# A change to a kernel

A Trainium2 kernel in raw Bass. Each change is traced through the code before it is run; then its result is given, and at the end why.

## The inputs

The reference program's inputs, by name, type and shape:

~~~text
x: float32 [32, 128, 128]
cond_64: float32 [32, 64]
mask_BxS_bf1: bool [32, 128]
L0_cond_wt: float32 [8, 128]
L0_cond_wg: float32 [8, 64]
L0_cond_w_gate: float32 [8, 128, 64]
L0_cond_w_up: float32 [8, 128, 64]
L0_cond_w_down: float32 [8, 64, 128]
L0_cond_sw_gate: float32 [128, 128]
L0_cond_sw_up: float32 [128, 128]
L0_cond_sw_down: float32 [128, 128]
L0_attn_W_qkv: float32 [128, 384]
L0_attn_b_qkv: float32 [384]
L0_attn_ln_w: float32 [128]
L0_attn_ln_b: float32 [128]
L0_cond2_g_norm: float32 [128]
L0_cond2_Wq: float32 [128, 1024]
L0_cond2_Wkv: float32 [128, 128]
L0_cond2_q_scale: float32 [64]
L0_cond2_k_scale: float32 [64]
L0_cond2_null_attn_bias: float32 [16]
L0_cond2_w0: float32 [1, 128]
L0_cond2_b0: float32 [128]
L0_cond2_g0: float32 [128]
L0_cond2_w1: float32 [128, 128]
L0_cond2_b1: float32 [128]
L0_cond2_g1: float32 [128]
L0_cond2_w2: float32 [128, 16]
L0_cond2_b2: float32 [16]
L0_cond2_Wout: float32 [1024, 128]
L0_cond2_g_out: float32 [128]
L0_ffn_w1_w: float32 [512, 128]
L0_ffn_w1_s: float32 [512]
L0_ffn_w2_w: float32 [512, 128]
L0_ffn_w2_s: float32 [512]
L0_ffn_h1_w: float32 [512, 512]
L0_ffn_h1_s: float32 [512]
L0_ffn_h2_w: float32 [512, 512]
L0_ffn_h2_s: float32 [512]
L0_ffn_w3_w: float32 [128, 512]
L0_ffn_w3_s: float32 [128]
~~~

## The kernel

This version passes the check below. Parts that the changes do not touch are left out, as marked.

~~~python
import concourse.bass as bass
from concourse import mybir
from contextlib import ExitStack
B, S, D = 32, 128, 128
GB = 4
NG = B // GB
GT = GB * S
E, EM = 8, 64
NC_ = E * EM // 128
NX = NC_ + 1
HEADS, DH = 16, 64
NP = HEADS // 2
NK = S + 1
HID = 512
NO = HID // 128
SPAN = 32
LN_EPS = 1e-5
BIG = 1e30
SCALE = 8.0
ORDER = {
    "pe": """
        rw.0 sim.0 exp.0 sim.1 exp.1-2 sim.2 exp.3 sim.3 exp.4 down.0 PT.0 sim.4 zT.0 PT.1 sim.5 qkv.0 l1.0 PT.2
# ... lines 23 to 29 stand in the diff
        PT.4 ex.6 PT.5 ex.7 l2.2 PV.1 PT.6 l2.3 ex.8 PT.7 ex.9 PV.2 ex.10 l3.0 PV.3 PT.8 l3.1 ex.11 PT.9 l3.2-3
        xnT.0 PT.10 ex.12 q.0 PV.4 q.1 ex.13 PT.11 q.2 ex.14 q.3 PT.12 ex.15 q.4-7 PV.5 PT.13-15 kT.0 PV.6-7
    """,
    "dve": """
        rw.0 xl.0 ln3.0 rwl.0 sim.0 exp.0 sim.1 exp.1-2 max.0 sim.2 exp.3 max.1-2 inv.0 sim.3 exp.4 zT.0 inv.1
# ... lines 35 to 41 stand in the diff
        pn.8-9 bias.14 ln2.0 pn.10-11 bias.15 pn.12-14 bias+.0 kv.0 pn.15 bias+.1-3 qn.0-3
    """,
    "sp": """
        rw.0 l4.0 maskn.0
    """,
}
def parsed(text):
    items = []
    for item in text.split():
        step, ks = item.split(".")
        first, *last = ks.split("-")
# ... lines 53 to 59 stand in the diff
SHIFT = {"A": 1, "B": 0, "C": -1}
USES = {"rw": "M", "exp": "MMM", "down": "M", "qkv": "MMM", "scores": "M", "mix": "M", "xnT": "M",
        "kv": "M", "q": "M", "ssq": "", "kT": "M", "sim": "SS", "PT": "T", "PV": "T", "zT": "M",
        "l1": "MM", "l2": "M", "l3": "M", "l4": "M"}
BANKS = {"M": 3, "S": 2, "T": 2}
def uses(step, k):
    if step == "qs":
        return "S" if k == 0 else ""
    return "MM" if (step, k) == ("exp", NX - 1) else USES.get(step, "")
def stages_of(it):
    return [s for s in "ABC" if 0 <= it + SHIFT[s] < NG]
def bank_plan():
    last, plan = {}, {}
    for it in range(-1, NG + 1):
        active, turn, here = stages_of(it), {r: 0 for r in BANKS}, {}
        for step, k in ORDER["pe"]:
            for n, ring in enumerate(uses(step, k)):
                bank = (ring, turn[ring] % BANKS[ring])
                turn[ring] += 1
                if STAGE[step] not in active:
                    continue
                here[step, k, n] = (bank, last.get(bank), it)
                last[bank] = (step, k, n, it)
        plan[it] = {u: (bank, before and (*before[:3], it - before[3])) for u, (bank, before, _) in here.items()}
    return plan
PLAN = bank_plan()
def layer_kernel(nc, a, out):
# ... lines 87 to 89 left out
    with ctx:
        def sb(name, shape, dt=fp32):
            return ctx.enter_context(nc.sbuf_tensor("sb_" + name, shape, dt))
        def sem(name):
            return ctx.enter_context(nc.semaphore("s_" + name))
        class Signal:
            def __init__(self, name, per_group):
                self.sem, self.per = sem(name), per_group
            def at(self, g, n):
                return max(g * self.per + n, 0)
        xg, xh, xl = sb("xg", [128, GT]), sb("xh", [128, GT], f32r), sb("xl", [128, GT], f32r)
        xs = sb("xs", [128, GB, D])
        x1 = sb("x1", [128, 3, GB, D])
        wgu = [sb("wgu" + n, [128, 2, NX * 128], f32r) for n in "hl"]
        wd = sb("wd", [128, NX, D])
        wqkv, wq2, wkv2, w12 = ([sb(name + n, [128, size], f32r) for n in "hl"]
                                for name, size in (("wqkv", 3 * D), ("wq2", HEADS * DH), ("wkv2", 2 * DH), ("w12", 2 * HID)))
        wout = sb("wout", [128, NP, D])
        h1, h2, w3 = sb("h1", [128, NO, HID]), sb("h2", [128, NO, HID]), sb("w3", [128, NO, D])
        wt, wgT, condT = sb("wt", [128, E]), sb("wgT", [64, E]), sb("condT", [64, B])
        pw1, pw2, pb2 = sb("pw1", [128, 128]), sb("pw2", [128, HEADS]), sb("pb2", [HEADS, 1])
        NCOL = 4 * NO + 8
        cols = sb("cols", [128, NCOL])
        w1s, w2s, h1s, h2s = (cols[:, NO * i:NO * i + NO] for i in range(4))
        bq, bk, gnorm, gout, qsc, ksc, nkey, nval = (cols[:, 4 * NO + i:4 * NO + i + 1] for i in range(8))
        NROW = 9 * 128 + 2 * DH + HEADS
        rows = sb("rows", [128, NROW])
        lnw, lnb, bv, w3s, pw0, pb0, pg0, pb1, pg1 = (rows[:, 128 * i:128 * i + 128] for i in range(9))
        nkey_r, nval_r = rows[:, 1152:1152 + DH], rows[:, 1152 + DH:1152 + 2 * DH]
        nbias = rows[:, 1152 + 2 * DH:NROW]
# ... lines 120 to 126 stand in the diff
        mhalf = sb("mhalf", [128, 16])
        route = sb("route", [128, B * E])[:]
        rg = sb("rg", [128, GB * E])
        wTh, wTl = sb("wTh", [E, GT], f32r), sb("wTl", [E, GT], f32r)
        bias0 = sb("bias0", [128, HEADS, S])
        biasm = sb("biasm", [128, HEADS, NK])
        maskn = sb("maskn", [128, GB, S])
        gs = sb("gs", [128, 2, GT])
        hT = sb("hT", [128, NX, GT])
        yT, xnT = ([sb(name + n, [128, GT], f32r) for n in "hl"] for name in ("yT", "xnT"))
        qT, kT = hT[:, 0], hT[:, 1]
        v1, st = (gs[:, n].rearrange("p (b d) -> p b d", b=GB) for n in range(2))
        sq = hT[:, 0:2]
        ksq = hT[:, 2, 0:GB * DH].rearrange("p (b d) -> p b d", b=GB)
        kd = hT[:, 2].rearrange("p (b n d) -> p b n d", b=GB, n=2)
        kv, n1 = (hT[:, n].rearrange("p (b d) -> p b d", b=GB) for n in (3, 4))
        bs = sb("bs", [128, 3, GB, 6])
        mv = sb("mv", [128, 3, GB, 2])
        ve = sb("ve", [128, 3, GB])
        idle = sb("idle", [128, 1])
        rstd = sb("rstd", [128, 3, GB])
        qs = sb("qs", [128, NP, GT])
        vs = sb("vs", [128, GB, DH])
        ss, rk = sb("ss", [128, GB]), sb("rk", [128, GB])
        qss, rq = sb("qss", [128, GB * HEADS]), sb("rq", [128, GB * HEADS])
        kbd = sb("kbd", [128, GB, 2, NK])
        sm = sb("sm", [128, HEADS, NK])
        nmx, den, rden = sb("nmx", [128, HEADS]), sb("den", [128, HEADS]), sb("rden", [128, HEADS])
        pT, oT = sb("pT", [128, HEADS, S]), sb("oT", [128, NP, S])
# ... lines 156 to 158 left out
        xT = qs[:].rearrange("p c t -> p (c t)")
# ... lines 160 to 163 left out
        prev = hB[0:HEADS, 2, 0:2 * S]
        cg = hB[0:64, 3, 0:B * E]
        r1 = [hB[:, 1, 64 + B * i:64 + B * (i + 1)] for i in range(6)]
        turned_bias = sm[:, :, 0:S]
# ... lines 168 to 182 left out
        toeplitz = nc.dram_tensor("toeplitz", (HEADS, 2 * S), fp32, kind="Internal").ap()
# ... lines 184 to 187 left out
        pa, pd, pp, pg = sem("pro_act"), sem("pro_dve"), sem("pro_pe"), sem("pro_pool")
        x_loaded, xs_loaded = Signal("x_loaded", 16), Signal("xs_loaded", 16)
        xb_ready = Signal("xb_ready", 1)
        x1_in_b, x1_in_c = Signal("x1_in_b", 1), Signal("x1_in_c", 1)
        own_x = Signal("own_x", 4)
        rw_taken, rw_psum, rw_turned = Signal("rw_taken", 1), Signal("rw_psum", 1), Signal("rw_turned", 1)
        expert_psum = Signal("expert_psum", 3 * NX - 1)
        x_high, x_low, w_high, w_low = Signal("x_high", 1), Signal("x_low", 1), sem("w_high"), sem("w_low")
        rw_low = Signal("rw_low", 1)
        gate_copied = Signal("gate_copied", NX)
        leaked = Signal("leaked", NX)
        upped = Signal("upped", NC_)
        hidden = Signal("hidden", NX)
        parts_high, parts_low = {n: sem("high_" + n) for n in parts}, {n: sem("low_" + n) for n in parts}
        y_low, xn_low, z_low = Signal("y_low", 1), Signal("xn_low", 1), Signal("z_low", 1)
        y_psum, y_copied = Signal("y_psum", 1), Signal("y_copied", 1)
        qkv_psum, qk_copied, v_ready = Signal("qkv_psum", 3), Signal("qk_copied", 2), Signal("v_ready", 1)
        scores_psum, banded = Signal("scores_psum", 1), Signal("banded", 1)
        mix_psum = Signal("mix_psum", 1)
        mixed = Signal("mixed", 1)
        n2_ready, xn_psum, xn_copied = Signal("n2_ready", 1), Signal("xn_psum", 1), Signal("xn_copied", 1)
        ln_var = {s: Signal("var_" + s, n) for s, n in (("x", 2), ("z", 1))}
        ln_eps = {s: Signal("eps_" + s, n) for s, n in (("x", 2), ("z", 1))}
        ln_rstd = {s: Signal("rstd_" + s, n) for s, n in (("x", 2), ("z", 1))}
        kv_psum, kv_copied, v_shifted = Signal("kv_psum", 1), Signal("kv_copied", 1), Signal("v_shifted", 1)
# ... lines 213 to 219 stand in the diff
        pt_psum = Signal("pt_psum", GB * 4)
        pt_copied = Signal("pt_copied", GB * 4)
        rden_ready, p_normed = Signal("rden_ready", GB * 4), Signal("p_normed", GB * 4)
        pv_psum, ot_copied = Signal("pv_psum", GB * 2), Signal("ot_copied", GB * 2)
        z_psum, n3_ready = Signal("z_psum", GB * 2), Signal("n3_ready", 1)
        zT_psum, zT_copied = Signal("zT_psum", 1), Signal("zT_copied", 1)
        l1_psum, silued, l1_ready = Signal("l1_psum", 2 * NO), Signal("silued", NO), Signal("l1_ready", NO)
        l2_psum, l2_ready = Signal("l2_psum", NO), Signal("l2_ready", NO)
        l3_psum, l3_ready = Signal("l3_psum", NO), Signal("l3_ready", NO)
        l4_psum, scaled, out_ready = Signal("l4_psum", 1), Signal("scaled", 1), Signal("out_ready", 1)
        stored = sem("stored")
        DRAINED = {}
        for c in range(NX):
            DRAINED |= {("exp", c, 0): (gate_copied, c + 1), ("exp", c, 2): (hidden, c + 1),
                        ("exp", c, 1): (upped, c + 1) if c < NC_ else (hidden, c + 1)}
        DRAINED |= {("rw", 0, 0): (rw_low, 1), ("down", 0, 0): (y_low, 1),
                    ("qkv", 0, 0): (qk_copied, 1), ("qkv", 0, 1): (qk_copied, 2), ("qkv", 0, 2): (v_ready, 1), ("scores", 0, 0): (banded, 1), ("mix", 0, 0): (mixed, 1),
                    ("xnT", 0, 0): (xn_low, 1), ("kv", 0, 0): (kv_copied, 1), ("qs", 0, 0): (ssq_copied, 1),
                    ("kT", 0, 0): (kT_copied, 1), ("zT", 0, 0): (z_low, 1), ("l4", 0, 0): (scaled, 1)}
        DRAINED |= {("q", c, 0): (q_copied, c + 1) for c in range(NP)}
        DRAINED |= {("sim", p // 2, p % 2): (biased, p + 1) for p in range(GB * NP)}
        DRAINED |= {("PT", n, 0): (pt_copied, n + 1) for n in range(4 * GB)}
        DRAINED |= {("PV", n, 0): (ot_copied, n + 1) for n in range(2 * GB)}
        for o in range(NO):
            DRAINED |= {("l1", o, 0): (silued, o + 1), ("l1", o, 1): (l1_ready, o + 1),
                        ("l2", o, 0): (l2_ready, o + 1), ("l3", o, 0): (l3_ready, o + 1)}
        def bank(it, step, k, n=0):
            return banks[PLAN[it][step, k, n][0]]
        def drained_before(it, step, k, n=0):
# ... lines 249 to 252 left out
            return signal, (SHIFT[STAGE[before[0]]] - before[3]) * signal.per + count
        def iterations(order, steps):
            def body(it):
                for step, k in order:
                    if STAGE[step] in stages_of(it):
                        steps[step](it, it + SHIFT[STAGE[step]], k)
# ... lines 259 to 262 left out
        def _(sp):
# ... lines 264 to 281 left out
            sp.dma_start(turned_bias, bass.AP(tensor=toeplitz.tensor, offset=0,
                                        ap=[[1, 128], [2 * S, HEADS], [1, S]])).then_inc(s_toepl, 16)
# ... lines 284 to 304 left out
            iterations(ORDER["sp"], {"rw": load_x, "maskn": load_mask, "l4": store})
            sp.wait_ge(stored, 16 * NG)
        @block.gpsimd
        def _(pool):
            pool.memset(ident[:], 0.0)
# ... lines 310 to 317 left out
            pool.iota(pi[:], [[0, 1]], base=S - 1, channel_multiplier=-1).then_inc(const, 1)
            pool.wait_ge(const, 1)
            pool.affine_select(ident[:], ident[:], [[-1, 128]], ALU.not_equal, 1.0, base=0, channel_multiplier=1)
            pool.affine_select(flip, flip, [[1, 128]], ALU.not_equal, 1.0, base=1 - S, channel_multiplier=1)
# ... lines 322 to 325 left out
            for e in range(E):
                pool.memset(prank[:, e:e + 1], float(E - e))
# ... lines 328 to 331 left out
            def power(out_, var, base, add, gate):
                pool.wait_ge(pd, gate)
                pool.tensor_scalar(prs[:, 0:1], var, add, 1.0, ALU.add, ALU.mult).then_inc(pg, 1)
# ... lines 335 to 360 left out
            def q_norm(it, g, k):
                pool.wait_ge(ssq_copied.sem, ssq_copied.at(g, 1))
                cut = slice(k * HEADS, (k + 1) * HEADS)
                pool.tensor_tensor(rq[:, cut], qss[:, cut], mhalf[:], ALU.pow).then_inc(q_rnorm.sem, 1)
            def bias(it, g, j):
# ... lines 366 to 368 left out
                pool.tensor_tensor(biasm[:, heads, 1:NK], bias0[:, heads],
                                   maskn[:, j // 4].unsqueeze(1).broadcast_to([128, 4, S]), ALU.add)\
                    .then_inc(bias_ready.sem, 1)
            def p_norm(it, g, j):
                heads = slice(j % 4 * 4, j % 4 * 4 + 4)
                pool.wait_ge(rden_ready.sem, rden_ready.at(g, j + 1))
                pool.tensor_tensor(sm[:, heads, 1:NK], sm[:, heads, 1:NK],
                                   rden[:, heads].unsqueeze(2).broadcast_to([128, 4, S]), ALU.mult)\
                    .then_inc(p_normed.sem, 1)
            iterations(ORDER["pool"], {"xb": add_lnb, "ln1": ln1, "ln2": ln2, "kv": k_norm, "qn": q_norm,
# ... lines 379 to 381 left out
        def _(act):
            for n in range(2):
# ... lines 384 to 386 left out
                act.activation(ph[2], banks["S", 0][:, 0:128], ACT.Copy).then_inc(pa, 1)
            act.wait_ge(pp, 4)
            act.wait_ge(load["pb2"], 16)
            act.activation(prev[:, 0:S], banks["S", 1][0:HEADS, 0:S], ACT.Identity, bias=pb2[:]).then_inc(pa, 1)
# ... lines 391 to 403 left out
            def expert(it, g, c):
# ... lines 405 to 409 left out
                act.activation(gs[:, c % 2], bank(it, "exp", c, 0)[:], ACT.Copy).then_inc(gate_copied.sem, 1)
# ... lines 411 to 414 left out
            def rw_copy(it, g, k):
                act.wait_ge(rw_psum.sem, rw_psum.at(g, 1))
                act.wait_ge(expert_psum.sem, expert_psum.at(g, 0))
                act.activation(wTh[:], bank(it, "rw", 0)[0:E], ACT.Copy).then_inc(rw_turned.sem, 1)
            def y_copy(it, g, k):
                act.wait_ge(y_psum.sem, y_psum.at(g, 1))
                act.wait_ge(qkv_psum.sem, qkv_psum.at(g, 0))
                act.activation(yT[0][:], bank(it, "down", 0)[:], ACT.Copy).then_inc(y_copied.sem, 1)
            def qk(it, g, k):
                for n, (dst, b) in enumerate(((qT, bq), (kT, bk))):
                    act.wait_ge(qkv_psum.sem, qkv_psum.at(g, n + 1))
                    act.wait_ge(scores_psum.sem, scores_psum.at(g, 0))
                    act.activation(dst, bank(it, "qkv", 0, n)[:], ACT.Identity, bias=b).then_inc(qk_copied.sem, 1)
            def xn(it, g, k):
# ... lines 429 to 431 left out
                act.activation(xnT[0][:], bank(it, "xnT", 0)[:], ACT.Copy, scale=gnorm).then_inc(xn_copied.sem, 1)
            def q_tile(it, g, c):
                act.wait_ge(q_psum.sem, q_psum.at(g, c + 1))
                act.wait_ge(ssq_psum.sem, ssq_psum.at(g, max(c - 1, 0)))
                act.activation(sq[:, c % 2], bank(it, "q", c)[:], ACT.Square).then_inc(q_squared.sem, 1)
            def kT_copy(it, g, k):
                act.wait_ge(kT_psum.sem, kT_psum.at(g, 1))
                act.wait_ge(sim_psum.sem, sim_psum.at(g, 0))
                src = bank(it, "kT", 0)[:].rearrange("p (b s) -> p b s", b=GB)
# ... lines 441 to 443 left out
            def exp(it, g, j):
# ... lines 445 to 448 left out
            def pt_copy(it, g, j):
# ... lines 450 to 452 left out
                act.activation(pT[:, heads].rearrange("p h s -> p (h s)"), bank(it, "PT", j)[:], ACT.Copy)\
                    .then_inc(pt_copied.sem, 1)
            def ot_copy(it, g, n):
# ... lines 456 to 458 left out
                act.activation(oT[:, pairs].rearrange("p c s -> p (c s)"), bank(it, "PV", n)[:],
                               ACT.Identity, bias=nval).then_inc(ot_copied.sem, 1)
            def zT_copy(it, g, k):
                act.wait_ge(zT_psum.sem, zT_psum.at(g, 1))
                act.wait_ge(l1_psum.sem, l1_psum.at(g, 0))
                act.activation(zT[0][:], bank(it, "zT", 0)[:], ACT.Copy, scale=gout).then_inc(zT_copied.sem, 1)
            def silu(it, g, o):
                act.wait_ge(l1_psum.sem, l1_psum.at(g, 2 * o + 1))
                act.wait_ge(l1_ready.sem, l1_ready.at(g, max(o - 1, 0)))
                act.activation(al[:, o % 2], bank(it, "l1", o, 0)[:], ACT.Silu, scale=w1s[:, o:o + 1])\
                    .then_inc(silued.sem, 1)
            def gelu2(it, g, o):
                act.wait_ge(l2_psum.sem, l2_psum.at(g, o + 1))
                act.wait_ge(l3_psum.sem, l3_psum.at(g, 0))
                act.activation(hB[:, o], bank(it, "l2", o)[:], ACT.Gelu, scale=h1s[:, o:o + 1]).then_inc(l2_ready.sem, 1)
            def gelu3(it, g, o):
                act.wait_ge(l3_psum.sem, l3_psum.at(g, o + 1))
                act.wait_ge(l2_psum.sem, l2_psum.at(g, NO))
                act.activation(hA[:, o], bank(it, "l3", o)[:], ACT.Gelu, scale=h2s[:, o:o + 1]).then_inc(l3_ready.sem, 1)
            act.wait_ge(load["cols"], 16)
            iterations(ORDER["act"], {"xh": x_split, "rw": rw_copy, "exp": expert, "down": y_copy, "qkv": qk,
                                           "xnT": xn, "q": q_tile, "kT": kT_copy,
                             "ex": exp, "PT": pt_copy, "PV": ot_copy, "zT": zT_copy,
                             "l1": silu, "l2": gelu2, "l3": gelu3})
        @block.vector
        def _(dve):
            done = [0]
            def link(ins):
                done[0] += 1
                ins.then_inc(pd, 1)
                dve.wait_ge(pd, done[0])
            def te(t):
# ... lines 491 to 499 stand in the diff
            link(dve.scalar_tensor_tensor(ph[3], pw0, pos[:], pb0, ALU.mult, ALU.add))
            link(dve.bn_stats(pst[:], ph[3]))
            link(dve.bn_aggr(pmv[:], pst[:]))
            dve.wait_ge(load["condT"], 16)
            dve.wait_ge(load["wgT"], 16)
            link(dve.tensor_tensor(cg.rearrange("p (b e) -> p b e", e=E), condT[:].unsqueeze(2).broadcast_to([64, B, E]),
                                   wgT[:].unsqueeze(1).broadcast_to([64, B, E]), ALU.mult))
            dve.wait_ge(pg, 2)
            link(dve.tensor_scalar(ph[0], ph[3], pmv[:, 0:1], prs[:, 1:2], ALU.subtract, ALU.mult))
            link(dve.tensor_tensor(ph[0], ph[0], pg0, ALU.mult))
            dve.wait_ge(pp, 2)
            link(dve.tensor_tensor(ph[3], banks["S", 1][:, 0:128], pb1, ALU.add))
            link(dve.bn_stats(pst[:], ph[3]))
            link(dve.bn_aggr(pmv[:], pst[:]))
            dve.wait_ge(pg, 4)
            link(dve.tensor_scalar(ph[0], ph[3], pmv[:, 0:1], prs[:, 1:2], ALU.subtract, ALU.mult))
            link(dve.tensor_tensor(ph[0], ph[0], pg1, ALU.mult))
            link(dve.tensor_tensor(nks, nkey_r, nkey_r, ALU.mult))
            link(dve.tensor_reduce(nkr[:, 0:1], nks, AX, ALU.add))
            dve.wait_ge(load["cols"], 16)
            link(dve.tensor_scalar(nkr[:, 1:2], nkr[:, 0:1], 1e-24, None, ALU.max))
            link(dve.tensor_copy(nkr[:, 0:1], nkey))
            dve.wait_ge(pg, 5)
            for b in range(GB):
                for n in range(2):
                    half = slice(64 * n, 64 * n + 64)
                    ins = dve.tensor_scalar(kbd[half, b, n, 0:1], nkr[half, 0:1], nkr[half, 2:3], ksc[half],
                                            ALU.mult, ALU.mult)
# ... lines 528 to 532 left out
            link(dve.tensor_scalar(lgt, banks["M", 0][:, 0:B * E], 0.5, None, ALU.mult))
# ... lines 534 to 538 left out
            link(dve.tensor_tensor(te(rt[2]), te(rt[1]), over(r1[2]), ALU.mult))
            rank = prank[:].unsqueeze(1).broadcast_to([128, B, E])
            def pick(scores, top, onehot):
                link(dve.tensor_reduce(top, te(scores), AX, ALU.max))
                link(dve.tensor_tensor(te(rt[3]), te(scores), over(top), ALU.is_equal))
                link(dve.tensor_tensor(te(rt[3]), te(rt[3]), rank, ALU.mult))
# ... lines 545 to 547 left out
            link(dve.scalar_tensor_tensor(rt[5], rt[4], -4.0, rt[2], ALU.mult, ALU.add))
# ... lines 549 to 553 left out
            link(dve.tensor_tensor(route, route, rt[2], ALU.mult))
            link(dve.tensor_tensor(te(route), te(route), over(r1[1]), ALU.mult))
# ... lines 556 to 563 left out
            def low(dst, src, high, scale, signal):
                if scale is None:
                    dve.tensor_tensor(dst, src, high.bitcast(fp32), ALU.subtract).then_inc(signal.sem, 1)
                else:
                    dve.scalar_tensor_tensor(dst, src, scale, high.bitcast(fp32), ALU.mult, ALU.subtract)\
                        .then_inc(signal.sem, 1)
            def y_split(it, g, k):
                dve.wait_ge(y_copied.sem, y_copied.at(g, 1))
                dve.wait_ge(qkv_psum.sem, qkv_psum.at(g, 0))
                low(yT[1][:], bank(it, "down", 0)[:], yT[0][:], None, y_low)
            def xn_split(it, g, k):
# ... lines 575 to 577 left out
                low(xnT[1][:], bank(it, "xnT", 0)[:], xnT[0][:], gnorm, xn_low)
            def z_split(it, g, k):
                dve.wait_ge(zT_copied.sem, zT_copied.at(g, 1))
                dve.wait_ge(l1_psum.sem, l1_psum.at(g, 0))
                low(zT[1][:], bank(it, "zT", 0)[:], zT[0][:], gout, z_low)
            def expert(it, g, c):
# ... lines 584 to 586 left out
                dve.scalar_tensor_tensor(gs[:, c % 2], gs[:, c % 2], 0.01, gs[:, c % 2], ALU.mult, ALU.max)\
# ... lines 588 to 591 left out
                dve.wait_ge(ssq_psum.sem, ssq_psum.at(g, 0))
                dve.wait_ge(kT_psum.sem, kT_psum.at(g, 0))
                dve.wait_ge(xn_psum.sem, xn_psum.at(g, 0))
                if c < NC_:
                    dve.tensor_tensor(gs[:, c % 2], bank(it, "exp", c, 1)[:], gs[:, c % 2], ALU.mult)\
# ... lines 597 to 599 left out
                    dve.tensor_tensor(hT[:, c], bank(it, "exp", c, 2)[:], gs[:, c % 2], ALU.mult)\
                        .then_inc(hidden.sem, 1)
                else:
                    dve.tensor_tensor(hT[:, c], bank(it, "exp", c, 1)[:], gs[:, c % 2], ALU.mult)\
# ... lines 604 to 611 left out
            def rw_split(it, g, k):
                dve.wait_ge(rw_turned.sem, rw_turned.at(g, 1))
                dve.wait_ge(expert_psum.sem, expert_psum.at(g, 0))
                dve.tensor_tensor(wTl[:], bank(it, "rw", 0)[0:E], wTh[:].bitcast(fp32), ALU.subtract)\
                    .then_inc(rw_low.sem, 1)
            def values(it, g, k):
                dve.wait_ge(qkv_psum.sem, qkv_psum.at(g, 3))
                dve.wait_ge(mix_psum.sem, mix_psum.at(g, 0))
                dve.tensor_tensor(v1, bank(it, "qkv", 0, 2)[:].rearrange("p (b d) -> p b d", b=GB), row4(bv), ALU.add)\
                    .then_inc(v_ready.sem, 1)
            def banding(it, g, k):
                dve.wait_ge(scores_psum.sem, scores_psum.at(g, 1))
                dve.wait_ge(mix_psum.sem, mix_psum.at(g, 0))
                dve.tensor_tensor(st, bank(it, "scores", 0)[:].rearrange("p (b s) -> p b s", b=GB),
                                  band[:].unsqueeze(1).broadcast_to([128, GB, S]), ALU.mult).then_inc(banded.sem, 1)
# ... lines 627 to 635 left out
            def norm(dst, src, which, signal):
                for b in range(GB):
                    ins = dve.tensor_scalar(dst[:, b], src[:, b], mv[:, which, b, 0:1], rstd[:, which, b:b + 1],
                                            ALU.subtract, ALU.mult)
                ins.then_inc(signal.sem, 1)
            def mix_stats(it, g, k):
                dve.wait_ge(mix_psum.sem, mix_psum.at(g, 1))
                stats(bank(it, "mix", 0)[:].rearrange("p (b d) -> p b d", b=GB), 0, own_x, g, 0, ln_var["x"])
            def ln_1(it, g, k):
# ... lines 645 to 647 left out
                norm(n1, bank(it, "mix", 0)[:].rearrange("p (b d) -> p b d", b=GB), 0, mixed)
                dve.wait_ge(mixed.sem, mixed.at(g, 1))
                dve.tensor_tensor(n1, n1, row4(lnw), ALU.mult).then_inc(own_x.sem, 1)
# ... lines 651 to 660 left out
            def move_to_c(it, g, k):
# ... lines 662 to 668 left out
            def keys(it, g, k):
                dve.wait_ge(kv_psum.sem, kv_psum.at(g, 1))
                dve.tensor_copy(kv.rearrange("p b d -> p (b d)"), bank(it, "kv", 0)[:]).then_inc(kv_copied.sem, 1)
                dve.wait_ge(kv_copied.sem, kv_copied.at(g, 1))
                dve.tensor_tensor(ksq, kv[:, :, 0:DH], kv[:, :, 0:DH], ALU.mult).then_inc(own_k.sem, 1)
                dve.wait_ge(own_k.sem, own_k.at(g, 1))
                dve.tensor_reduce(ss[:], ksq, AX, ALU.add).then_inc(own_k.sem, 1)
                dve.wait_ge(own_k.sem, own_k.at(g, 2))
                dve.tensor_scalar(ss[:], ss[:], 1e-24, None, ALU.max).then_inc(k_squares.sem, 1)
            def values_shift(it, g, k):
                dve.wait_ge(kv_copied.sem, kv_copied.at(g, 1))
                dve.wait_ge(pv_psum.sem, pv_psum.at(g, 0))
                dve.tensor_tensor(vs[:], kv[:, :, DH:2 * DH], nval_r.unsqueeze(1).broadcast_to([128, GB, DH]), ALU.subtract)\
                    .then_inc(v_shifted.sem, 1)
            def q_copy(it, g, c):
                dve.wait_ge(q_squared.sem, q_squared.at(g, c + 1))
                dve.wait_ge(sim_psum.sem, sim_psum.at(g, 0))
                dve.tensor_scalar(qs[:, c], bank(it, "q", c)[:], qsc, None, ALU.mult).then_inc(q_copied.sem, 1)
            def mask_scores(it, g, k):
                dve.wait_ge(mask_loaded.sem, mask_loaded.at(g, 16))
                dve.wait_ge(bias_ready.sem, bias_ready.at(g, 0))
                dve.tensor_scalar(maskn[:], mask[:], -1.0, BIG, ALU.add, ALU.mult).then_inc(mask_row.sem, 1)
            def keys_normed(it, g, k):
                dve.wait_ge(k_rnorm.sem, k_rnorm.at(g, 1))
                dve.wait_ge(kT_psum.sem, kT_psum.at(g, 0))
                for n in range(2):
                    ins = dve.tensor_tensor(kd[:, :, n], kv[:, :, 0:DH], rk[:].unsqueeze(2).broadcast_to([128, GB, DH]),
                                            ALU.mult)
# ... lines 697 to 705 stand in the diff
                dve.wait_ge(bias_ready.sem, bias_ready.at(g, j + 1))
                dve.wait_ge(pt_psum.sem, pt_psum.at(g, j - 3))
                for m in range(2):
                    dve.wait_ge(sim_psum.sem, sim_psum.at(g, 2 * j + m + 1))
                    for n in range(2):
                        h = 4 * (j % 4) + 2 * m + n
                        ins = dve.scalar_tensor_tensor(sm[:, h], bank(it, "sim", j, m)[:, n * NK:(n + 1) * NK],
                                                       rq[:, k * HEADS + h:k * HEADS + h + 1], biasm[:, h],
                                                       ALU.mult, ALU.add)
                    ins.then_inc(biased.sem, 1)
            def maxima(it, g, j):
                heads = slice(j % 4 * 4, j % 4 * 4 + 4)
                dve.wait_ge(biased.sem, biased.at(g, 2 * j + 2))
                dve.tensor_reduce(nmx[:, heads], sm[:, heads], AX, ALU.max, negate=True).then_inc(max_ready.sem, 1)
            def sums_inverse(it, g, j):
                heads = slice(j % 4 * 4, j % 4 * 4 + 4)
                dve.wait_ge(exps.sem, exps.at(g, j + 1))
                dve.reciprocal(rden[:, heads], den[:, heads]).then_inc(rden_ready.sem, 1)
            z_rows = zbank[:].rearrange("p (b d) -> p b d", b=GB)
            def z_stats(it, g, k):
                dve.wait_ge(z_psum.sem, z_psum.at(g, 2 * GB))
                stats(z_rows, 2, own_z, g, 0, ln_var["z"])
            def ln_z(it, g, k):
                dve.wait_ge(ln_rstd["z"].sem, ln_rstd["z"].at(g, 1))
                dve.wait_ge(ln_var["z"].sem, ln_var["z"].at(g, 1))
                dve.wait_ge(zT_psum.sem, zT_psum.at(g, 0))
                norm(n3, z_rows, 2, n3_ready)
            def gated(it, g, o):
                dve.wait_ge(silued.sem, silued.at(g, o + 1))
                dve.wait_ge(l1_psum.sem, l1_psum.at(g, 2 * o + 2))
                dve.wait_ge(l4_psum.sem, l4_psum.at(g, 0))
                dve.scalar_tensor_tensor(hA[:, o], bank(it, "l1", o, 1)[:], w2s[:, o:o + 1], al[:, o % 2],
                                         ALU.mult, ALU.mult).then_inc(l1_ready.sem, 1)
            def result(it, g, k):
                dve.wait_ge(l4_psum.sem, l4_psum.at(g, 1))
                dve.wait_ge(stored, g * 16)
                dve.tensor_tensor(res[:], bank(it, "l4", 0)[:].rearrange("p (b d) -> p b d", b=GB), row4(w3s), ALU.mult)\
                    .then_inc(scaled.sem, 1)
                dve.wait_ge(scaled.sem, scaled.at(g, 1))
                dve.wait_ge(x1_in_c.sem, x1_in_c.at(g, 1))
# ... lines 746 to 752 stand in the diff
        @block.tensor
        def _(pe):
            pe.wait_ge(const, 3)
            pe.wait_ge(load["pw1"], 16)
            pe.wait_ge(load["pw2"], 16)
            for n in range(2):
                pe.wait_ge(pa, 1 + 2 * n)
                pe.transpose(banks["S", 0][:, 0:128], ph[1], ident[:]).then_inc(pp, 1)
                pe.wait_ge(pa, 2 + 2 * n)
                if n == 0:
                    pe.matmul(banks["S", 1][:, 0:128], ph[2], pw1[:], start=True, stop=True).then_inc(pp, 1)
                else:
                    pe.matmul(banks["S", 1][0:HEADS, 0:S], pw2[:], ph[2], start=True, stop=True).then_inc(pp, 1)
            pe.wait_ge(pd, 4)
            pe.wait_ge(load["wt"], 16)
            pe.wait_ge(load["xT"], 16)
            pe.matmul(banks["M", 0][:, 0:B * E], ones[:], cg, start=True, stop=True)
            for b in range(B):
                ins = pe.matmul(banks["M", 0][:, b * E:(b + 1) * E], xT[:, b * S:(b + 1) * S], wt[:],
                                start=False, stop=True, skip_group_check=True)
            ins.then_inc(pp, 1)
            pe.wait_ge(s_toepl, 16)
            for n in range(4):
                pe.matmul(banks["ST"[n // 2], n % 2][:], flip, turned_bias[:, 4 * n:4 * n + 4],
                          start=True, stop=True).then_inc(pp, 1)
            pe.wait_ge(pa, 10)
            def three(ps, w, x, start=True, stop=True):
                for n, (i, j) in enumerate(((0, 0), (0, 1), (1, 0))):
                    ins = pe.matmul(ps, w[i], x[j], start=start and n == 0, stop=stop and n == 2)
                return ins
            def free(it, step, k, n=0, *data):
                events = {signal: SHIFT[STAGE[step]] * signal.per + count for signal, count in data}
# ... lines 785 to 790 left out
                return bank(it, step, k, n)
# ... lines 792 to 798 left out
            def expert(it, g, c):
                cut = slice(c * 128, (c + 1) * 128)
                for n in range(2):
                    three(free(it, "exp", c, n, (x_low, 1))[:], [w[:, n, cut] for w in wgu], (xh[:], xl[:]))\
                        .then_inc(expert_psum.sem, 1)
                if c < NC_:
                    ps = free(it, "exp", c, 2, (rw_low, 1))
                    pe.matmul(ps[:], sel[:, c], wTh[:], start=True, stop=False)
                    pe.matmul(ps[:], sel[:, c], wTl[:], start=False, stop=True).then_inc(expert_psum.sem, 1)
            def rw_turn(it, g, k):
                ps = free(it, "rw", 0, 0, (rw_taken, 1))
                for b in range(GB):
                    ins = pe.transpose(ps[0:E, b * S:(b + 1) * S], rg[:, b * E:(b + 1) * E], ident[:])
                ins.then_inc(rw_psum.sem, 1)
            def down(it, g, k):
                weights("wd")
                ps = free(it, "down", 0, 0, (hidden, 1))
                for c in range(NX):
                    if c > 0:
                        pe.wait_ge(hidden.sem, hidden.at(g, c + 1))
                    ins = pe.matmul(ps[:], wd[:, c], hT[:, c], start=(c == 0), stop=(c == NX - 1))
                ins.then_inc(y_psum.sem, 1)
            def qkv(it, g, k):
                weights("wqkv")
                for n in range(2):
                    three(free(it, "qkv", 0, n, (y_low, 1))[:], [w[:, n * D:(n + 1) * D] for w in wqkv],
                          [y[:] for y in yT]).then_inc(qkv_psum.sem, 1)
                ps = free(it, "qkv", 0, 2)
                for b in range(GB):
                    ins = three(ps[:, b * D:(b + 1) * D], [y[:, b * S:(b + 1) * S] for y in yT],
                                [w[:, 2 * D:3 * D] for w in wqkv])
                ins.then_inc(qkv_psum.sem, 1)
            def scores(it, g, k):
                ps = free(it, "scores", 0, 0, (qk_copied, 2))
                for b in range(GB):
                    cut = slice(b * S, (b + 1) * S)
                    ins = pe.matmul(ps[:, cut], kT[:, cut], qT[:, cut], start=True, stop=True)
                ins.then_inc(scores_psum.sem, 1)
            def mix(it, g, k):
                ps = free(it, "mix", 0, 0, (v_ready, 1), (banded, 1))
                for b in range(GB):
                    ins = pe.matmul(ps[:, b * D:(b + 1) * D], st[:, b], v1[:, b], start=True, stop=True)
                ins.then_inc(mix_psum.sem, 1)
            def turn(it, step, src, ready, g, signal):
                ps = free(it, step, 0, 0, (ready, 1))
                for b in range(GB):
                    ins = pe.transpose(ps[:, b * S:(b + 1) * S], src(b), ident[:])
                ins.then_inc(signal.sem, 1)
            def xn_turn(it, g, k):
                turn(it, "xnT", lambda b: n1[:, b], n2_ready, g, xn_psum)
            def kv_proj(it, g, k):
                weights("wkv2")
                ps = free(it, "kv", 0, 0, (xn_low, 1))
                for b in range(GB):
                    ins = three(ps[:, b * 128:(b + 1) * 128], [x[:, b * S:(b + 1) * S] for x in xnT], [w[:] for w in wkv2])
                ins.then_inc(kv_psum.sem, 1)
            def q_proj(it, g, c):
                weights("wq2")
                three(free(it, "q", c, 0, (xn_low, 1))[:], [w[:, c * 128:(c + 1) * 128] for w in wq2], [x[:] for x in xnT])\
                    .then_inc(q_psum.sem, 1)
            def q_sum(it, g, c):
# ... lines 860 to 868 stand in the diff
                k = j // 4
                for m in range(2):
                    pe.matmul(free(it, "sim", j, m, (kT_copied, 1), (q_copied, NP))[:, 0:2 * NK],
                              qs[:, 2 * (j % 4) + m, k * S:(k + 1) * S], kbd[:, k].rearrange("p n s -> p (n s)"), start=True, stop=True).then_inc(sim_psum.sem, 1)
            def p_turn(it, g, j):
                ps = free(it, "PT", j, 0, (p_normed, j + 1))
                for h in range(4):
                    ins = pe.transpose(ps[:, h * S:(h + 1) * S], sm[:, j % 4 * 4 + h, 1:NK], ident[:])
                ins.then_inc(pt_psum.sem, 1)
            def pv(it, g, n):
                ps = free(it, "PV", n, 0, (v_shifted, 1), (pt_copied, 2 * n + 2))
                for odd in range(2):
                    ins = pe.matmul(ps[DH * odd:DH * (odd + 1)].rearrange("p (h s) -> p h s", h=4), vs[:, n // 2],
                                    pT[:, n % 2 * 8 + odd:n % 2 * 8 + 8:2], start=True, stop=True)
                ins.then_inc(pv_psum.sem, 1)
            def z_proj(it, g, n):
                weights("wout")
                if n == 0:
                    pe.wait_ge(n3_ready.sem, n3_ready.at(g, 0))
                pe.wait_ge(ot_copied.sem, ot_copied.at(g, n + 1))
                k = n // 2
                for c in range(n % 2 * 4, n % 2 * 4 + 4):
                    ins = pe.matmul(zbank[:, k * D:(k + 1) * D], oT[:, c], wout[:, c], start=(c == 0), stop=(c == NP - 1))
                ins.then_inc(z_psum.sem, 1)
            def z_turn(it, g, k):
                turn(it, "zT", lambda b: n3[:, b], n3_ready, g, zT_psum)
            def layer1(it, g, o):
                weights("w12")
                for n in range(2):
                    first = n * HID + o * 128
                    three(free(it, "l1", o, n, (z_low, 1))[:], [w[:, first:first + 128] for w in w12], [z[:] for z in zT])\
                        .then_inc(l1_psum.sem, 1)
            def layer(step, w, src, ready, signal):
                def part(it, g, o):
                    weights("h1", "h2")
                    ps = free(it, step, o, 0, (ready, 1 if o == 0 else NO))
                    for c in range(NO):
                        if o == 0 and c > 0:
                            pe.wait_ge(ready.sem, ready.at(g, c + 1))
                        ins = pe.matmul(ps[:], w[:, c, o * 128:(o + 1) * 128], src[:, c], start=(c == 0), stop=(c == NO - 1))
                    ins.then_inc(signal.sem, 1)
                return part
            def layer4(it, g, k):
                weights("w3")
                ps = free(it, "l4", 0, 0, (l3_ready, NO))
                for b in range(GB):
                    for c in range(NO):
                        ins = pe.matmul(ps[:, b * D:(b + 1) * D], hA[:, c, b * S:(b + 1) * S], w3[:, c],
                                        start=(c == 0), stop=(c == NO - 1))
# ... lines 918 to 924 stand in the diff
    import numpy as np
    import concourse.bacc as bacc
    from concourse.bass_utils import run_bass_kernel_spmd
    x, cond = np.asarray(inputs["x"]), np.asarray(inputs["cond_64"])
    i = {k: np.asarray(v) for k, v in inputs.items()}
    L = {k[3:]: v for k, v in i.items() if k.startswith("L0_")}
    def tiles(w):
        return w.reshape(-1, 128, w.shape[1]).transpose(1, 0, 2)
    def col(v):
        return v.reshape(-1, 128).T
    twice = lambda v: np.concatenate([v, v])
    wexp = lambda w, s: np.concatenate([w.transpose(1, 0, 2).reshape(D, E * EM), s], axis=1)
    arrays = {
        "x": x,
        "xT": x.reshape(B * S, D).T,
        "mask": i["mask_BxS_bf1"].reshape(B * S),
        "cols": np.concatenate(
            [col(L["ffn_w1_s"]), col(L["ffn_w2_s"]), col(L["ffn_h1_s"]), col(L["ffn_h2_s"]),
             col(L["attn_b_qkv"][0:D]), col(L["attn_b_qkv"][D:2 * D]), col(L["cond2_g_norm"]), col(L["cond2_g_out"]),
             col(twice(L["cond2_q_scale"])), col(twice(L["cond2_k_scale"])), col(twice(cond[0])), col(twice(cond[1]))],
            axis=1),
        "rows": np.concatenate(
            [L["attn_ln_w"], L["attn_ln_b"], L["attn_b_qkv"][2 * D:], L["ffn_w3_s"], L["cond2_w0"][0], L["cond2_b0"],
             L["cond2_g0"], L["cond2_b1"], L["cond2_g1"], cond[0], cond[1], L["cond2_null_attn_bias"]])[None],
        "wt": L["cond_wt"].T, "wgT": L["cond_wg"].T, "condT": cond.T,
# ... lines 950 to 961 left out
    out = nc.dram_tensor("out_y", (B, S, D), mybir.dt.float32, kind="ExternalOutput").ap()
# ... lines 963 to 965 left out
~~~

## The check

Each version is built for the chip and then run in the instruction-level simulator with its race detector on. The run must end, and the outputs must be finite and agree with the reference within bounds. A version can fail by a data race, a semaphore race, a deadlock, NaN or inf, wrong values, a read of memory that it has not written, or a refusal by the build. The simulator fills memory that was never written with NaN and refuses most reads of bytes that still belong to an earlier tile.

## Change 1, to the kernel above

~~~diff
--- before.py
+++ after.py
@@ -23,7 +23,7 @@
         sim.6 l1.1 PV.0 l1.2-3 l2.0 sim.7 PT.3 scores.0 l2.1 PT.4 sim.8 z.0 PT.5 l2.2 sim.9 l2.3 mix.0 PV.1 PT.6
         sim.10 l3.0 PT.7 sim.11 z.1 PV.2 sim.12 PV.3 PT.8 l3.1 z.2 PT.9 sim.13 l3.2-3 z.3 xnT.0 PT.10 sim.14
         PV.4 q.0-1 sim.15 PT.11 kv.0 qs.0 l4.0 qs.1 q.2-3 PT.12 q.4 qs.2 PV.5 qs.3 q.5 z.4 qs.4 q.6 qs.5 q.7
-        qs.6 PT.13 qs.7 PT.14 z.5 PT.15 kT.0 PV.6-7 z.6-7
+        qs.6 PT.13 qs.7 PT.14 z.5 qst.0 PT.15 kT.0 PV.6-7 z.6-7
     """,
     "act": """
         xh.0 rw.0 exp.0-4 ex.0-2 PT.0 down.0 zT.0 ex.3 PT.1 qkv.0 l1.0-1 PT.2 l1.2-3 ex.4-5 PT.3 PV.0 l2.0-1
@@ -35,7 +35,7 @@
         max.3 inv.2 sim.4 down.0 zl.0 inv.3 sim.5 move1.0 max.4 qkv.0 l1.0 max.5 l1.1-2 sim.6 l1.3 inv.4 move2.0
         max.6 sim.7 inv.5 scores.0 max.7 sim.8 max.8 inv.6 sim.9 inv.7 mix.0 max.9 sim.10 sim.11 inv.8 max.10
         inv.9 ln1.0 inv.10 sim.12 max.11 ln2.0 sim.13 max.12 xnT.0 inv.11 sim.14 max.13 q.0 sim.15 inv.12 max.14
-        q.1 kv.0 inv.13 max.15 l4.0 inv.14 maskn.0 q.2-3 inv.15 kT.0 q.4-7 ssq.0 vs.0
+        q.1 kv.0 inv.13 max.15 l4.0 inv.14 maskn.0 q.2-3 inv.15 kT.0 q.4-7 ssq.0 ssc.0 vs.0
     """,
     "pool": """
         zT.0 pn.0 bias.4 pn.1 bias.5 pn.2 bias.6 pn.3 bias.7-10 pn.4 bias.11 pn.5-7 bias.12 ln1.0 bias.13 xb.0
@@ -53,7 +53,7 @@
         items += [(step, k) for k in range(int(first), int(last[0] if last else first) + 1)]
     return items
 ORDER = {engine: parsed(text) for engine, text in ORDER.items()}
-STAGE = {s: "A" for s in ("rw", "exp", "down", "qkv", "scores", "mix", "xnT", "kv", "q", "qs", "ssq", "qn", "kT",
+STAGE = {s: "A" for s in ("rw", "exp", "down", "qkv", "scores", "mix", "xnT", "kv", "q", "qs", "qst", "ssq", "ssc", "qn", "kT",
                           "bias+", "maskn", "xb", "ln1", "ln2", "xh", "xl", "rwl", "vs")}
 STAGE |= {s: "B" for s in ("bias", "sim", "max", "ex", "inv", "pn", "PT", "PV", "z", "move2")}
 STAGE |= {s: "C" for s in ("ln3", "zT", "zl", "l1", "l2", "l3", "l4", "move1")}
@@ -120,7 +120,8 @@
         mask = sb("mask", [128, GB, S], u8)
         ident = sb("ident", [128, 128])
         band = sb("band", [128, 128])
-        halves = sb("halves", [128, 2])
+        heads2 = sb("heads2", [128, 64])
+        ssT = sb("ssT", [128, S])
         ones = sb("ones", [64, 128])
         sel = sb("sel", [E, NC_, 128], f32r)
         eps = sb("eps", [128, GB])
@@ -213,7 +214,8 @@
         k_squares, k_rnorm, k_normed = Signal("k_squares", 1), Signal("k_rnorm", 1), Signal("k_normed", 1)
         kT_psum, kT_copied = Signal("kT_psum", 1), Signal("kT_copied", 1)
         q_psum, q_squared, q_copied = Signal("q_psum", NP), Signal("q_squared", NP), Signal("q_copied", NP)
-        ssq_psum, ssq_copied, q_rnorm = Signal("ssq_psum", NP), Signal("ssq_copied", 1), Signal("q_rnorm", GB)
+        ssq_psum, ssq_scaled, q_rnorm = Signal("ssq_psum", NP), Signal("ssq_scaled", 1), Signal("q_rnorm", GB)
+        ssq_turned, ssq_copied = Signal("ssq_turned", 1), Signal("ssq_copied", 1)
         mask_row, bias_ready = Signal("mask_row", 1), Signal("bias_ready", 4 * GB)
         sim_psum, biased = Signal("sim_psum", GB * NP), Signal("biased", GB * NP)
         max_ready, exps = Signal("max_ready", GB * 4), Signal("exps", GB * 4)
@@ -491,9 +493,9 @@
                 return t.rearrange("p (b e) -> p b e", e=E)
             def over(t):
                 return t.unsqueeze(2).broadcast_to([128, B, E])
+            dve.memset(heads2[:], 0.0)
             for n in range(2):
-                for m in range(2):
-                    dve.memset(halves[64 * m:64 * m + 64, n:n + 1], float(n == m))
+                dve.memset(heads2[64 * n:64 * n + 64, 30 + n:31 + n], 1.0)
             dve.wait_ge(load["rows"], 16)
             dve.wait_ge(const, 3)
             dve.tensor_copy(sel[:].rearrange("e c m -> e (c m)"), sel_raw).then_inc(w_low, 1)
@@ -697,9 +699,15 @@
                 ins.then_inc(k_normed.sem, 1)
             def q_sums(it, g, k):
                 dve.wait_ge(ssq_psum.sem, ssq_psum.at(g, NP))
+                dve.wait_ge(ssq_turned.sem, ssq_turned.at(g, 0))
+                dve.tensor_scalar(ssT[:], bank(it, "qs", 0)[:, 0:S], 1.0 / SCALE ** 2, 1e-24 / SCALE ** 2,
+                                  ALU.mult, ALU.max).then_inc(ssq_scaled.sem, 1)
+            def q_sums_copy(it, g, k):
+                dve.wait_ge(ssq_turned.sem, ssq_turned.at(g, 1))
                 dve.wait_ge(biased.sem, biased.at(g, 0))
-                dve.tensor_scalar(qss[:], bank(it, "qs", 0)[:, 0:GB * HEADS], 1.0 / SCALE ** 2, 1e-24 / SCALE ** 2,
-                                  ALU.mult, ALU.max).then_inc(ssq_copied.sem, 1)
+                dve.tensor_copy(qss[:].rearrange("p (b h) -> p b h", b=GB),
+                                bank(it, "qs", 0)[:, S:2 * S].rearrange("p (b h) -> p b h", b=GB)[:, :, 0:HEADS])\
+                    .then_inc(ssq_copied.sem, 1)
             def score(it, g, j):
                 k = j // 4
                 dve.wait_ge(q_rnorm.sem, q_rnorm.at(g, k + 1))
@@ -746,7 +754,7 @@
                 dve.tensor_tensor(res[:], res[:], x1[:, 2], ALU.add).then_inc(out_ready.sem, 1)
             iterations(ORDER["dve"], {
                 "rw": rw_take, "exp": expert, "qkv": values, "scores": banding, "mix": mix_stats, "ln1": ln_1, "ln2": ln_2,
-                "kv": keys, "kT": keys_normed, "q": q_copy, "ssq": q_sums, "maskn": mask_scores, "move1": move_to_c,
+                "kv": keys, "kT": keys_normed, "q": q_copy, "ssq": q_sums, "ssc": q_sums_copy, "maskn": mask_scores, "move1": move_to_c,
                 "move2": move_to_b, "sim": score, "max": maxima, "inv": sums_inverse,
                 "xl": x_split, "vs": values_shift, "down": y_split, "xnT": xn_split, "zl": z_split, "rwl": rw_split,
                 "ln3": z_stats, "zT": ln_z, "l1": gated, "l4": result})
@@ -860,9 +868,13 @@
                 ps = free(it, "qs", 0) if c == 0 else bank(it, "qs", 0)
                 pe.wait_ge(q_squared.sem, q_squared.at(g, c + 1))
                 for b in range(GB):
-                    ins = pe.matmul(ps[:, b * HEADS + 2 * c:b * HEADS + 2 * c + 2], sq[:, c % 2, b * S:(b + 1) * S],
-                                    halves[:], start=True, stop=True)
+                    ins = pe.matmul(ps[32 * b:32 * b + 32, 0:S], heads2[:, 30 - 2 * c:62 - 2 * c],
+                                    sq[:, c % 2, b * S:(b + 1) * S], start=(c == 0), stop=(c == NP - 1),
+                                    skip_group_check=True)
                 ins.then_inc(ssq_psum.sem, 1)
+            def q_sums_turn(it, g, k):
+                pe.wait_ge(ssq_scaled.sem, ssq_scaled.at(g, 1))
+                pe.transpose(bank(it, "qs", 0)[:, S:2 * S], ssT[:], ident[:]).then_inc(ssq_turned.sem, 1)
             def k_turn(it, g, k):
                 turn(it, "kT", lambda b: kd[:, b].rearrange("p n d -> p (n d)"), k_normed, g, kT_psum)
             def sim(it, g, j):
@@ -918,7 +930,7 @@
                 ins.then_inc(l4_psum.sem, 1)
             iterations(ORDER["pe"], {
                 "rw": rw_turn, "exp": expert, "down": down, "qkv": qkv, "scores": scores, "mix": mix, "xnT": xn_turn,
-                "kv": kv_proj, "q": q_proj, "qs": q_sum, "kT": k_turn, "sim": sim, "PT": p_turn, "PV": pv,
+                "kv": kv_proj, "q": q_proj, "qs": q_sum, "qst": q_sums_turn, "kT": k_turn, "sim": sim, "PT": p_turn, "PV": pv,
                 "z": z_proj, "zT": z_turn, "l1": layer1, "l2": layer("l2", h1, hA, l1_ready, l2_psum),
                 "l3": layer("l3", h2, hB, l2_ready, l3_psum), "l4": layer4})
 def kernel(**inputs):
~~~

### Trace

1. The diff, hunk by hunk.
 - PE order: `qst.0` is added after `z.5` and before `PT.15`.
 - DVE order: `ssc.0` is added between `ssq.0` and `vs.0`.
 - `STAGE`: `qst` and `ssc` join stage A.
 - SBUF: `halves` [128,2] goes; `heads2` [128,64] and `ssT` [128,128] come.
 - Semaphores: `ssq_scaled` and `ssq_turned` are new, one per group; `ssq_copied` stays.
 - DVE prologue: three memsets of `heads2` replace four of `halves`.
 - `q_sums` now writes `ssT`; the new `q_sums_copy` writes `qss`.
 - The DVE table gains `ssc`.
 - `q_sum` swaps its operands and accumulates over c; `q_sums_turn` transposes into columns S:2S.
 - The PE table gains `qst`.

2. Orders and the bank plan. `uses("qst", 0)` falls to `USES.get` and gives "", so the S ring does not shift. `bank(it, "qs", 0)` is found for each of the three later users, and all are stage A in the same iteration. `DRAINED["qs",0,0]` is still `(ssq_copied, 1)`, now incremented by the last reader of the bank. The next `sim` on that bank therefore waits for the copy. Closed.

3. Deadlock? PE runs `qs.7 PT.14 z.5 qst.0 PT.15 kT.0`. `qst` waits for `ssq_scaled` at g+1, from DVE `ssq.0`, which follows `inv.15 kT.0 q.4-7`. DVE `kT.0` needs `k_rnorm` from pool `kv.0`, after `pn.12-14 bias+.0`. `pn.14` needs `inv.14`, earlier on DVE. The left-out waits of `bias` and `k_norm` already preceded `ssq.0`. PE `z.5` needs `PV.5` on ACT, after `q.4-7`; `q.7` needs six `ssq_psum` from `qs.0` to `qs.5`. None of these needs `qst` or `PT.15`. `ssc` needs `qst`; `vs.0` needs PV.7 of the preceding group, after PE `kT.0`, whose `k_normed` comes earlier on DVE. No cycle appears.

4. Index check of `heads2`. Column 30 is one on partitions 0-63, column 31 on 64-127. For c=0 the slice is 30:62, so local columns 0 and 1 carry the heads. For c=3 it is 24:56, with ones at local 6 and 7. For c=7 it is 16:48, with ones at 14 and 15. Head index is 2c+n and columns 16-31 stay zero. Slices stay inside 64.

5. The matmul shapes. Stationary is [128,32], moving is [128,128], output is [32,128] at partition 0, 32, 64 or 96. The Trainium skill's TensorE page allows output starts at 0/32/64/96 as column tiles. All operands are fp32 in SBUF and the output is in one bank. Legal on that page.

6. Does `start=(c == 0)` for four b in one bank erase a neighbour's sum? The skill's PSUM page clears bits per bank × written quadrant, and each b has its own quadrant. All four starts occur in c=0, before any accumulation. For c=1 to 7 the bits stay set. The transpose may clear the bank's bits, but not its data, and the sums have been read by then. Closed.

7. `ssT`. Rows 32b to 32b+31 for b=0..3 cover all 128 partitions, columns 0:128, so `q_sums` reads no unwritten byte. Padding rows become 1e-24/64, a normal fp32. Overwriting: `ssq_turned.at(g, 0)` = g, so group 1 waits for group 0's transpose; group 0 waits for 0. RAW: `qst` waits for g+1 on `ssq_scaled`. Closed on both sides.

8. The transpose gives `[s, S+32b+h]`. The copy views 128 columns as (4,32), keeps 0:16, and fills `qss[s, 16b+h]`, the old layout. Scaling and floor are unchanged. One PSUM input, fp32 output in SBUF: legal. `dve.wait_ge(biased.sem, biased.at(g, 0))` moved along with the `qss` write, so the reuse of `qss` and `rq` is still guarded. Pool `q_norm` waits for `ssq_copied`, now incremented by the `qss` writer. Bank conflict: DVE reads under `ssq_psum` 8(g+1), PE writes after `ssq_scaled`, DVE reads after `ssq_turned`. Alternation is strict.

9. `sq` reuse: ACT's `ssq_psum.at(g, max(c - 1, 0))` still counts one increment per c, after its last b. Unchanged. SBUF grows by 760 bytes per partition; several allocations are left out, so no total is formed.

10. The prologue memsets. `dve.memset(heads2[:], 0.0)` writes all 128×64 elements. The next instruction, `dve.memset(heads2[0:64, 30:31], 1.0)`, writes bytes the first also writes. The third writes `heads2[64:128, 31:32]`. There is no `link`, no `then_inc` and no wait among them. The removed code had four disjoint [64,1] blocks, so no overlap existed.

11. Does something else order those writes? The Vector page's hold rule starts an instruction late when its start quadrant differs from the last output's. The third starts at quadrant 2 after quadrant 0, so it is held. The second starts at quadrant 0, like the first, and memset has no input, so it is not held by its own output; what `hold_next` adds is nothing, there being no pointer scalar. The page also says the DRAIN is not a data-visibility fence. Its measured stale case is read-after-write; for two writes in one FIFO the Trainium skill does not state the landing order. Elsewhere the printed prologue puts `link` round dependent DVE instructions. The overlap of the first two memsets is thus unordered by any semaphore, on every schedule.

12. What about PE's first read of `heads2`? `qs.0` follows long chains of later DVE signals such as `x_low` and `hidden`, as for `halves`. The read comes after these; the open point is only which write the detector sees as ordered.

13. Weighing. Indices, accumulation, layout, bank turns and waits of the new path close. The one access without a closing line is the zero memset of `heads2` followed at once by the overlapping memset of ones, a write-after-write on one engine with no semaphore. If the detector takes queue order as enough for two DVE writes, the version would pass; otherwise the race would be met in the prologue, before anything else. The forecast leans slightly to the race.

Verdict before the run: it fails with a data race (chance of passing: 45 in 100).

### Result

The version failed with a data race.

~~~text
RaceCondition: Single-core race (core 0)
WRITE(sb_heads2) without proper synchronization with prior op WRITE(sb_heads2) which is DVE instruction #1, but this WRITE is only synchronized with DVE instructions through #0.
Prior Instruction I-3121 : DVE Memset out=[dt.float32@sb_heads2_set:[[64, 128], [1, 64]]] mode=Const constant=0 
Current Instruction I-3122 : DVE Memset out=[dt.float32@sb_heads2_set+30:[[64, 64], [1, 1]]] mode=Const constant=1065353216 
~~~

## Trying a fix

Step 10 found it: I-3121 is the zero memset, DVE instruction #1, and I-3122 the `n = 0` memset, synchronized only through #0. Disjoint blocks, as `halves` had, remove the overlap; `link` would shift every later `pd` count, such as `pe.wait_ge(pd, 4)`.

~~~diff
--- before.py
+++ after.py
@@ -494,7 +494,9 @@
             def over(t):
                 return t.unsqueeze(2).broadcast_to([128, B, E])
-            dve.memset(heads2[:], 0.0)
+            dve.memset(heads2[:, 0:30], 0.0)
+            dve.memset(heads2[:, 32:64], 0.0)
             for n in range(2):
-                dve.memset(heads2[64 * n:64 * n + 64, 30 + n:31 + n], 1.0)
+                for m in range(2):
+                    dve.memset(heads2[64 * m:64 * m + 64, 30 + n:31 + n], float(n == m))
             dve.wait_ge(load["rows"], 16)
             dve.wait_ge(const, 3)
~~~

Columns 0:30, 30, 31 and 32:64 are each written once on all 128 partitions, so no two memsets overlap and no byte stays unwritten. The values are those of before, and no semaphore count moves. The remaining risk lies in what the race hid: the four-quadrant accumulation, the transpose into the same bank, and the new waits. The trace closes these, so a pass is likely. Chance of passing: 87 in 100.

The patched version passed the check.

The run confirms that six memsets over disjoint blocks satisfy the check, and that the accumulation, the transpose and the new waits pass with them; the patched version was not run on a chip. The patch cures the fault: each byte of `heads2` has one writer, so no order among these memsets is needed. It gives up the single whole-tile zero memset and keeps the rest of the change, adding no wait and no semaphore.

## Why change 1 failed

For two overlapping Vector engine writes to SBUF, even issued one after the other, the check wants a semaphore wait or an explicit drain that orders them; that queue order is not enough comes from the race report. The four memsets of `halves` needed none, because no two of them wrote the same byte.

On silicon the harm is unclear: the Trainium skill's Vector engine page measures stale same-engine reads after writes and says that the DRAIN is no visibility fence, but this pair is a write after a write.

The trace in hindsight. The forecast was right, for the right cause. Step 10 decided it: "There is no `link`, no `then_inc` and no wait among them"; step 13 left open whether queue order counts, and the message settles that it does not for this pair. Step 11 rightly did not close the pair by the hold rule. The third memset also overlaps the zero memset; the message names only the first pair, and the patched version removes both overlaps.

Recounted: slices 30:62, 24:56 and 16:48, group heads in columns 16b to 16b+15, and 760 bytes of growth (256 + 512 − 8) agree with the code. Step 3's deadlock check rested partly on left-out waits of `bias` and `k_norm`; the patched version keeps those orders and ends.

To carry over. When two Vector engine instructions in raw Bass write overlapping bytes of SBUF, such as a whole-tile zero followed by a patch, either make the writes disjoint or order them by a semaphore wait or an explicit drain; this checker does not accept queue order for them.
